# A change to a kernel

A Trainium2 kernel in raw Bass. Each change is traced through the code before it is run; then its result is given, and at the end why.

## The inputs

The reference program's inputs, by name, type and shape:

~~~text
x: float32 [32, 128, 144]
cond_1152: float32 [32, 144]
L0_cond_W_qkv: float32 [144, 432]
L0_cond_b_qkv: float32 [432]
L0_cond_W_proj: float32 [144, 144]
L0_cond_b_proj: float32 [144]
L0_cond_W_fc1: float32 [144, 576]
L0_cond_b_fc1: float32 [576]
L0_cond_W_fc2: float32 [576, 144]
L0_cond_b_fc2: float32 [144]
L0_cond_W_ada: float32 [144, 864]
L0_cond_b_ada: float32 [864]
L1_cond_w_adaln: float32 [144, 864]
L1_cond_b_adaln: float32 [864]
L1_cond_w_qkv: float32 [144, 432]
L1_cond_b_qkv: float32 [432]
L1_cond_w_proj: float32 [144, 144]
L1_cond_b_proj: float32 [144]
L1_cond_w_gate: float32 [144, 4]
L1_cond_w1: float32 [4, 144, 576]
L1_cond_b1: float32 [4, 576]
L1_cond_w2: float32 [4, 576, 144]
L1_cond_b2: float32 [4, 144]
L2_cond_ln1_w: float32 [144]
L2_cond_ln1_b: float32 [144]
L2_cond_wq: float32 [144, 144]
L2_cond_wk: float32 [144, 144]
L2_cond_wv: float32 [144, 144]
L2_cond_wo: float32 [144, 144]
L2_cond_wo_b: float32 [144]
L2_cond_ln2_w: float32 [144]
L2_cond_ln2_b: float32 [144]
L2_cond_fc1_w: float32 [144, 576]
L2_cond_fc1_b: float32 [576]
L2_cond_fc2_w: float32 [576, 144]
L2_cond_fc2_b: float32 [144]
L2_cond_ada_w: float32 [144, 864]
L2_cond_ada_b: float32 [864]
L3_cond_P: float32 [144, 64]
L3_cond_W: float32 [2016, 144]
L3_cond_b: float32 [2016]
~~~

## The kernel

This version passes the check below. Parts that the changes do not touch are left out, as marked.

~~~python
import numpy as np
import concourse.bass as bass
from concourse import mybir
from contextlib import ExitStack
F32 = mybir.dt.float32
F32R = mybir.dt.float32r
ALU = mybir.AluOpType
ACT = mybir.ActivationFunctionType
AX = mybir.AxisListType
NB, T, C = 32, 128, 144
NH, HD = 16, 9
LAYERS = 3
C0 = 128
C1 = C - C0 + 1
S3 = 3 * C1
XW = C0 + S3
G, HG, HP = 4, 4, 32
WQKV = 2 * G * 128 + C
WC = 3 * C
FF = 4 * C
NE = 4
# ... lines 22 to 24 left out
WM = (FF, NE * FF + NE, FF)
WMX = max(WM)
# ... lines 27 to 29 left out
MT = 4
NM = NB // MT
NP = NB // 2
NL = NP + MT // 2
# ... lines 34 to 38 left out
K_ID, K_MQ, K_MK, K_MH, K_MW, K_IOTA, K_EYE, K_SGN, K_LOW = 0, 128, 129, 130, 131, 132, 133, 197, 261
K_N = K_LOW + NE * NE
# ... lines 41 to 48 left out
def program(nc, d, out, gates_dram, skew_dram):
    ctx = ExitStack()
    with ctx:
# ... lines 52 to 56 left out
        K = sb("K", [128, K_N])
        ident = K[:, K_ID:K_ID + 128]
# ... lines 59 to 66 left out
        col1 = sb("col1", [S3, LAYERS, 4, NB])
# ... lines 68 to 70 left out
        Mhi, Mlo = sb("Mhi", [C0, WMX], F32R), sb("Mlo", [C0, WMX], F32R)
        MW3 = sb("MW3", [128, WMX], F32R)
# ... lines 73 to 78 left out
        hs = sb("hs", [S3, MT * 128])
        hshi = sb("hshi", [S3, MT * 128], F32R)
# ... lines 81 to 108 left out
        def raw(n):
            return BIG[:, RAW0:RAW0 + n], BIG[0:S3, RAW0 + n:RAW0 + 2 * n]
# ... lines 111 to 121 left out
        VG = 4
        VB = [sb(f"VB{n}", [128, VG * C]) for n in range(2)]
# ... lines 124 to 143 left out
        PS = [PSA[:, 0:512], PSA[:, 512:1024], PSB[:, 0:512], PSB[:, 512:1024]]
# ... lines 145 to 150 left out
        m_cast, m_split = sem("mlp_weights_cast"), sem("mlp_weights_split")
# ... lines 152 to 156 left out
        s_st0, s_var, s_ln = sem("first_stats"), sem("variance_ready"), sem("rstd_steps")
        xh_ready, xt_done = sem("xh_ready"), sem("xt_done")
# ... lines 159 to 191 left out
        def rstd_part(l, mlp, part):
            return 2 * (2 * l + mlp) + part
# ... lines 194 to 196 left out
        def n_batch(l, mlp):
            return (2 * l + mlp) * NB
        def n_gated(l, mlp):
            return (l + mlp + int(l == 2)) * NB
        def n_h(l, mlp):
            return l * (NP + NM + 1) + mlp * (NP + 1)
# ... lines 203 to 210 left out
        def qkv_bank(pn, s):
            return PS[3 if pn % NP == 0 and s else 4]
# ... lines 213 to 223 left out
        def _(sp):
            sp.dma_start(ctmp[:, 0, :], d["cond_t"][0:C0, :]).then_inc(ld_cond, 16)
            sp.dma_start(ctmp[0:C - C0, 1, :], d["cond_t"][C0:C, :]).then_inc(ld_cond, 16)
            sp.dma_start(K[:, :], d["consts"]).then_inc(ld_cond, 16)
# ... lines 228 to 233 left out
            def load_raw(name, n, s):
                wr, wr3 = raw(n)
                sp.dma_start(wr, d[name][0:C0, :]).then_inc(s, 16)
                for k in range(3):
                    load_rows(sp, wr3[k * C1:(k + 1) * C1, :], d[name], s)
# ... lines 239 to 253 left out
            sp.dma_start(lnc[0:S3, 4:8], d["ln_col"][C0:XW, :]).then_inc(ld_ln, 16)
# ... lines 255 to 258 left out
            for l in range(LAYERS):
                sp.wait_ge(a_split, 2 * l + 2)
                sp.wait_ge(s_cps, LAYERS)
                load_raw(f"wm{l}", WM[l], ld_wm)
# ... lines 263 to 268 left out
                def sp_step(b, u):
                    wait(sp, res_done, n_batch(l, 0) + b - 3)
                    sp.dma_start(gate[:, u, :], gates_dram[cut(b, 1), 2 * l * C:(2 * l + 1) * C]
                                 .broadcast_to([128, C])).then_inc(gate_ld[u], 16)
                def load_mlp_gate(m, par):
                    wait(sp, res_done, n_batch(l, 1) + MT * (m - 1) if m > 1 else n_batch(l, 0))
# ... lines 275 to 285 left out
                sp.wait_ge(m_split, 8 * (l + 1))
# ... lines 287 to 316 left out
        def _(dve):
# ... lines 318 to 348 left out
            def columns(l, ps):
                dve.wait_ge(s_ct, 1 if l == 0 else LAYERS)
                V.tensor_copy(col0[:, l, :, :], ps[:, 0:128].rearrange("p (k n) -> p k n", k=4))
                V.tensor_copy(col1[:, l, :, :], ps[0:S3, 128:256].rearrange("p (k n) -> p k n", k=4)).then_inc(s_cev, 1)
            def columns_rest():
# ... lines 354 to 358 left out
                for ph in range(2):
                    for t, rows, c in ((col0, C0, 0), (col1, S3, 4)):
                        b_ = lnc[0:rows, c + 2 * ph + 1:c + 2 * ph + 2]
                        last = V.scalar_tensor_tensor(t[0:rows, L2, 2 * ph, :], t[0:rows, L2, 2 * ph + 1, :], b_,
                                                      t[0:rows, L2, 2 * ph, :], ALU.mult, ALU.add)
                last.then_inc(s_cln, 1)
                dve.wait_ge(s_cln, 1)
                for ph in range(2):
                    for t, rows, c in ((col0, C0, 0), (col1, S3, 4)):
                        last = V.tensor_scalar(t[0:rows, L2, 2 * ph + 1, :], t[0:rows, L2, 2 * ph + 1, :],
                                               lnc[0:rows, c + 2 * ph:c + 2 * ph + 1], None, ALU.mult)
                last.then_inc(s_cln, 1)
            def qkv_split(l):
                wr, wr3 = raw(WQKV)
                dve.wait_ge(a_cast, 2 * l + 2)
                (qk, v), (qk3, v3) = compact(wr, C0), compact(wr3, S3)
                hi, lo, w3 = (t[:, 0:2 * C].rearrange("p (h w) -> p h w", w=HD) for t in (Ahi, Alo, AW3))
                V.tensor_tensor(lo, qk, hi.bitcast(F32), ALU.subtract)
                V.tensor_tensor(Alo[:, 2 * C:WC], v, Ahi[:, 2 * C:WC].bitcast(F32), ALU.subtract).then_inc(a_split, 1)
                m = K[0:S3, K_MW:K_MW + 1]
# ... lines 379 to 392 stand in the diff
                if k == 0:
                    dve.wait_ge(s_st0, n) if l + mlp == 0 else dve.wait_ge(res_done, n_batch(l, mlp) - NB + n)
                    V.tensor_tensor(mean[:, at], st6[:, at, 1], st6[:, at, 4], ALU.add)
                    V.tensor_tensor(rtmp[:, 0, at], st6[:, at, 1], st6[:, at, 4], ALU.subtract)
                    V.tensor_tensor(var[:, at], st6[:, at, 2], st6[:, at, 5], ALU.add).then_inc(s_var, 1)
                elif k == 1:
                    dve.wait_ge(s_var, 3 * r + 1)
                    V.tensor_scalar(mean[:, at], mean[:, at], 0.5, None, ALU.mult)
                    V.tensor_scalar(var[:, at], var[:, at], 1.0 / C, EPS[l], ALU.mult, ALU.add)
                    V.tensor_tensor(rtmp[:, 0, at], rtmp[:, 0, at], rtmp[:, 0, at], ALU.mult).then_inc(s_var, 1)
                elif k == 2:
                    dve.wait_ge(s_var, 3 * r + 2)
                    V.scalar_tensor_tensor(var[:, at], rtmp[:, 0, at], 0.25, var[:, at], ALU.mult, ALU.add).then_inc(s_var, 1)
                elif k == 3:
                    dve.wait_ge(s_var, 3 * r + 3)
                    bits = var[:, at].bitcast(mybir.dt.int32)
                    V.tensor_scalar(rtmp[:, 1, at].bitcast(mybir.dt.int32), bits, -0.5, float(RSQRT_BITS), ALU.mult, ALU.add)
                    V.tensor_scalar(var[:, at], var[:, at], -0.5, None, ALU.mult).then_inc(s_ln, 1)
                else:
                    y, new = rtmp[:, 1, at], rstd[:, at] if k == 12 else rtmp[:, 1, at]
                    dve.wait_ge(s_ln, 10 * r + k - 3)
                    if k % 3 == 1:
                        V.tensor_tensor(rtmp[:, 2, at], y, y, ALU.mult).then_inc(s_ln, 1)
                    elif k % 3 == 2:
                        V.tensor_tensor(rtmp[:, 2, at], rtmp[:, 2, at], var[:, at], ALU.mult).then_inc(s_ln, 1)
                    else:
                        V.scalar_tensor_tensor(new, rtmp[:, 2, at], 1.5, y, ALU.add, ALU.mult).then_inc(s_ln, 1)
            def deviations(l, mlp, part):
                for k in range(13):
                    deviation(l, mlp, part, k)
                dve.wait_ge(s_ln, 10 * rstd_part(l, mlp, part) + 10)
            def normalise(b, slot):
                mu, rs = mean[:, cut(b, 1)], rstd[:, cut(b, 1)]
                V.tensor_scalar(xh[:, slot, 0:C0], xb(b, 0, C0), mu, rs, ALU.subtract, ALU.mult)
                tail = xh[:, slot, C0:XW].rearrange("p (k c) -> p k c", k=3)[:, :, 0:C1 - 1]
                src = xb(b, C0, C).rearrange("p (o c) -> p o c", o=1).broadcast_to([128, 3, C1 - 1])
                V.tensor_scalar(tail, src, mu, rs, ALU.subtract, ALU.mult).then_inc(xh_ready, 1)
            def low_parts(par, n0, n1):
                V.tensor_tensor(hlo[:, par, n0:n1], hf[:, n0:n1], hhi[:, par, n0:n1].bitcast(F32), ALU.subtract)
                V.scalar_tensor_tensor(h3[0:S3, par, n0:n1], hshi[:, n0:n1].bitcast(F32), K[0:S3, K_MH:K_MH + 1], hs[:, n0:n1],
# ... lines 433 to 441 left out
            def attention(l):
                def h_second(P):
                    dve.wait_ge(hhi_ready, n_h(l, 0) + P + 1)
                    n0 = 256 * (P == NP + 1)
                    low_parts(0 if P >= NP else P % 2, n0, n0 + 256)
                def qk_low(pn, s):
                    dve.wait_ge(v_ev, 2 * pn + s + 1)
                    ps = qkv_bank(pn, s)[:, 0:2 * C].rearrange("p (k h w) -> p k h w", k=2, h=NH)
                    for k, at in ((0, 2 * HD), (1, HD)):
                        last = V.tensor_tensor(qt[:, s, k, :, at:at + HD], ps[:, k], qt[:, s, k, :, 0:HD].bitcast(F32), ALU.subtract)
# ... lines 452 to 457 left out
                def max_row(b, u):
                    dve.wait_ge(mt_done, NB * l + b + 1)
                    q = Q[:, u // 2, :, (u % 2) * 128:(u % 2) * 128 + 128]
                    V.tensor_tensor(q, q.bitcast(F32), PS[5][:, 0:128].rearrange("p (o n) -> p o n", o=1).broadcast_to([128, G, 128]),
                                    ALU.add).then_inc(mrow, 1)
                def back_heads(b):
                    rows = tail_bank(b)[:, 0:256].rearrange("p (s w) -> p s w", w=HP)[:, :, 0:2 * (HD + 1)]
                    return rows.rearrange("p s (j w) -> p s j w", j=2)
                def inverse_sums(b, u):
                    dve.wait_ge(otr_done, NB * l + b + 1)
                    V.reciprocal(rsum[:, u % 2, :].rearrange("p (s j) -> p s j", j=2), back_heads(b)[:, :, :, HD]).then_inc(rs_done, 1)
                def normalise_out(b, u):
                    dve.wait_ge(rs_done, NB * l + b + 1)
                    V.tensor_tensor(oq[:, u % 2, 0:C].rearrange("p (s j w) -> p s j w", j=2, w=HD),
                                    back_heads(b)[:, :, :, 0:HD],
                                    rsum[:, u % 2, :].rearrange("p (s j o) -> p s j o", j=2, o=1).broadcast_to([128, 8, 2, HD]),
# ... lines 474 to 480 stand in the diff
                        if dev:
                            deviation(*dev, k)
                    e, o = 2 * i, 2 * i + 1
                    if at(0):
                        row_max(e, 0)
                    step(0)
                    if 0 <= i + 1 < NL:
                        h_second(i + 1)
                    if stats:
                        first_stats(stats)
                    if late:
                        late(0)
                    step(1)
# ... lines 494 to 499 stand in the diff
                        late(1)
                    step(3)
                    if 0 <= o - 4 < NB:
                        inverse_sums(o - 4, o % 2)
                        normalise_out(o - 4, o % 2)
                    step(4)
                    if at(-1):
                        qk_low(NP * l + i + 1, 0)
                    step(5)
                    if at(0):
                        max_row(e, e % 4)
                    if late:
                        late(2)
                    step(6)
                    if 0 <= i + 2 < NL:
                        normalise((e + 4) % NB, e % 4)
# ... lines 516 to 519 left out
                    if late:
                        late(3)
# ... lines 522 to 533 left out
                        normalise_out(e - 2, e % 2)
                    step(12)
                    if at(0):
                        max_row(o, o % 4)
                    if 0 <= o - 4 < NB:
                        update(o - 4)
                    if at(-1):
                        qk_low(NP * l + i + 1, 1)
                    if dev:
                        dve.wait_ge(s_ln, 10 * rstd_part(*dev) + 10)
                def gated_at(b, u):
                    dve.wait_ge(y_done, NB * l + b + 1)
                    dve.wait_ge(gate_ld[u], 16 * (NB // 4 * l + b // 4 + 1))
                    gated(tail_bank(b)[:, 0:C], gate[:, u, :], b)
                def passage(rows, low):
                    b = NB - 4
# ... lines 550 to 555 stand in the diff
                    update(b + 1)
                    inverse_sums(b + 2, 0)
                    normalise_out(b + 2, 0)
                    inverse_sums(b + 3, 1)
                    normalise_out(b + 3, 1)
                    gated_at(b + 2, 2)
                    update(b + 2)
                    if l != 1:
                        rows(2, 0)
                        low(1, 1)
                    gated_at(b + 3, 3)
                    if l == 1:
                        low(1, 1)
                    update(b + 3)
                return pair, qk_low, h_second, passage
            def mlp(l, nxt):
# ... lines 572 to 580 left out
                def router(m, first):
# ... lines 582 to 590 left out
                    low = K[:, K_LOW:K_N].rearrange("p (o e j) -> p o e j", o=1, e=NE).broadcast_to([128, MT, NE, NE])
# ... lines 592 to 622 left out
                    V.tensor_tensor(df, m0, m1, ALU.subtract).then_inc(g_steps, 1)
                    V.tensor_tensor(t0, r0, r1, ALU.subtract)
                    V.tensor_tensor(t1, r0, r1, ALU.add).then_inc(g_steps, 1)
                cw = rt[:, 240:256]
                def exponent_start():
                    dve.wait_ge(sk_ld, 64)
                    dve.wait_ge(pv_done, 2 * NB)
                    sgn = K[:, K_SGN:K_SGN + RD].rearrange("p (o j) -> p o j", o=1).broadcast_to([128, NHALF, RD])
# ... lines 631 to 645 left out
                def exponent_out(k):
# ... lines 647 to 660 left out
                    elif k == 4:
# ... lines 662 to 665 left out
                        V.tensor_tensor(A, A2, A3, ALU.subtract).then_inc(r_ev, 1)
# ... lines 667 to 677 left out
                def expert_sums(m, e, batches, gate_par=None, gr=None):
                    if l != 1 and batches[0] == 0:
                        wait(dve, res_done, n_batch(l, 1) + MT * m)
# ... lines 681 to 705 left out
                def mlp_out(m, par, gr, part=range(MT)):
                    last_n = (n_unit(l) + EXPERTS[l] * (m + 1)) * MT
                    n0 = n_batch(l, 1) + MT * m
# ... lines 709 to 724 left out
                def mlp_step(m, par):
# ... lines 726 to 764 left out
                    next_low(NP * (l + 1), 0)
                    expert_sums(m, 2, range(1, 2))
                    next_low(NP * (l + 1), 1)
# ... lines 768 to 789 left out
                def dense_step(m, par):
                    gr_out = (m - 1) // 2
                    turned = l == LAYERS - 1 and m >= 2
                    if m == 0:
                        dve.wait_ge(pv_done, NB * (l + 1))
                        V.memset(hm[64:65, HM_SLOT[0][9], :], 1.0).then_inc(hm_ones, 1)
                        for k in range(4):
                            deviation(l, 1, 1, k)
                        return
                    if m == 1:
                        expert_sums(0, 0, range(1), 0, 0)
                        for k in range(4, 8):
                            deviation(l, 1, 1, k)
# ... lines 803 to 807 left out
                        for k in range(8, 13):
                            deviation(l, 1, 1, k)
# ... lines 810 to 812 left out
                        dve.wait_ge(s_ln, 10 * rstd_part(l, 1, 1) + 10)
# ... lines 814 to 845 left out
                    if m == 7 and nxt:
                        next_low(NP * (l + 1), 0)
                        next_low(NP * (l + 1), 1)
                return mlp_rows, mlp_low, mlp_step if l == 1 else dense_step, mlp_out
            attentions = [attention(l) for l in range(LAYERS)]
            for l in range(LAYERS):
                pair, passage = attentions[l][0], attentions[l][3]
                rows, low, step, mlp_out = mlp(l, attentions[l + 1] if l + 1 < LAYERS else None)
                if l == 0:
                    constant_parts()
                    first_stats(0)
                    columns(0, PS[1])
                    deviations(0, 0, 0)
                    pair(-2)
                    qkv_split(0)
                    dve.wait_ge(h3_set, 1)
                    pair(-1, stats=1)
                    V.memset(MW3[:, :].bitcast(F32), 0.0).then_inc(s_const, 1)
                    first_stats(2)
                    first_stats(3)
# ... lines 866 to 880 stand in the diff
                before = mlp_out
        @block.scalar
        def _(act):
            S = nc.scalar
            act.wait_ge(ld_cond, 48)
            S.activation(ctmp[:, 2, :], ctmp[:, 0, :], ACT.Exp, scale=-1.0).then_inc(s_e, 1)
            S.activation(ctmp[0:C - C0, 3, :], ctmp[0:C - C0, 1, :], ACT.Exp, scale=-1.0).then_inc(s_e, 1)
            wr, wr3 = raw(WQKV)
            act.dma_start(wr, d["wqkv0"][0:C0, :]).then_inc(ld_wq, 16)
            for k in range(3):
                load_rows(act, wr3[k * C1:(k + 1) * C1, :], d["wqkv0"], ld_wq)
            act.wait_ge(s_const, 2)
            def column_rows(l, ps):
                act.wait_ge(s_cps, l + 1)
                S.activation(crow[:, l, :], ps[:, 0:XW], ACT.Identity, bias=onec[:, 0:1]).then_inc(s_crow, 1)
            column_rows(0, PS[0])
            act.wait_ge(q_ps, 1)
            S.activation(QA[:, :], PS[6][:, 0:C], ACT.Copy).then_inc(q_at, 1)
            act.dma_start(AG0, d["ada_gate"][0:C0, :]).then_inc(ld_gw, 16)
            load_rows(act, AG1, d["ada_gate"], ld_gw)
# ... lines 901 to 914 stand in the diff
                wait(act, qkv_ps, NB * l)
                for t, (qk, v) in ((Ahi, compact(wr, C0)), (AW3[0:S3, :], compact(wr3, S3))):
                    S.activation(t[:, 0:2 * C].rearrange("p (h w) -> p h w", w=HD), qk, ACT.Copy)
                    S.activation(t[:, 2 * C:WC], v, ACT.Copy).then_inc(a_cast, 1)
            def setup_rest():
                act.wait_ge(s_cps, LAYERS)
                column_rows(1, PS[7][:, 0:XW])
                column_rows(2, PS[7][:, 256:256 + XW])
                act.wait_ge(s_gps, 1)
                S.activation(gate_rows, PS[6][:, 0:GT], ACT.Copy).then_inc(s_gev, 1)
            def skew_copies():
                act.wait_ge(sk_ps, 2)
                for h in range(2):
                    S.activation(SV[:, h * 512:(h + 1) * 512], PS[2 + h][:, :], ACT.Copy).then_inc(sk_ev, 1)
            def attention(l):
                def h_modulate(P):
                    act.wait_ge(xt_done, n_h(l, 0) + P + 1)
                    wait(act, h_ready, n_h(l, 0) + P)
                    n0, kind = 256 * (P == NP + 1), 2 * (P >= NP)
                    for s in range(2):
                        b = (2 * P + s) % NB
                        S.activation(hf[:, n0 + s * 128:n0 + (s + 1) * 128], PS[5][:, s * 128:(s + 1) * 128], ACT.Identity,
                                     scale=col0[:, l, kind + 1, b:b + 1], bias=col0[:, l, kind, b:b + 1])
                        last = S.activation(hs[:, n0 + s * 128:n0 + (s + 1) * 128], PS[5][0:S3, 256 + s * 128:256 + (s + 1) * 128],
                                            ACT.Identity, scale=col1[:, l, kind + 1, b:b + 1], bias=col1[:, l, kind, b:b + 1])
                    last.then_inc(hf_ready, 1)
                def h_high(P):
                    act.wait_ge(hf_ready, n_h(l, 0) + P + 1)
                    if P >= 2:
                        act.wait_ge(qkv_ps, 2 * (NP * l + min(P, NP) - 1))
                    else:
                        wait(act, f1_done, n_f1(l) - FTOT[l - 1] * (1 - P))
                    n0 = 256 * (P == NP + 1)
                    S.activation(hhi[:, 0 if P >= NP else P % 2, n0:n0 + 256], hf[:, n0:n0 + 256], ACT.Copy)
                    S.activation(hshi[:, n0:n0 + 256], hs[:, n0:n0 + 256], ACT.Copy).then_inc(hhi_ready, 1)
                def qkv_high(pn, s):
# ... lines 951 to 955 left out
                    if pn % NP == 0:
                        act.wait_ge(va_zero, 1) if l < 2 else act.wait_ge(va_set, 2)
                    src = ps[:, 0:2 * C].rearrange("p (k h w) -> p k h w", k=2, h=NH)
                    S.activation(qt[:, s, :, :, 0:HD], src, ACT.Copy).then_inc(qk_hi, 1)
                    S.activation(V_heads(n % 4), ps[:, 2 * C:WC].rearrange("p (j h w) -> p j h w", j=2, h=8), ACT.Copy)\
                        .then_inc(v_ev, 1)
                def qk_double(pn, s):
                    n = 2 * pn + s
                    act.wait_ge(qk_hi, n + 1)
                    S.activation(qt_dup[s], qt[:, s, :, :, 0:HD].bitcast(F32), ACT.Copy).then_inc(qk_dup, 1)
                def qk_copy(pn, j):
# ... lines 967 to 969 left out
                    S.activation((Q, KK)[j % 2][:, pn % 2, :, s * 128:(s + 1) * 128],
                                 turn_bank(pn, j)[:, :].rearrange("p (g n) -> p g n", g=G), ACT.Copy).then_inc(qk_rd, 1)
                def exps(b, u, a):
                    act.wait_ge(s2_done, 2 * (NB * l + b) + 2 - a)
                    if b == 0:
                        wait(act, f2_done, n_unit(l) * MT)
                    if l == 1 and b == 0:
                        act.wait_ge(sk_st, 64)
                    wait(act, pv_done, NB * l + b - 1)
                    S.activation(PT[:, u % 2, a, :], PSB[:, :], ACT.Exp, scale=float(HD) ** -0.5).then_inc(exp_done, 1)
                def out_copy(b, u):
                    n = NB * l + b
                    act.wait_ge(pv_done, n + 1)
                    wait(act, otr_done, n - 1)
                    S.activation(OTs[:, u % 2, :], PS[6][:, 0:256], ACT.Copy).then_inc(ot_ev, 1)
                def oT_copy(b, u):
                    n = NB * l + b
                    act.wait_ge(ot2_done, n + 1)
# ... lines 988 to 994 stand in the diff
                    last = 0 <= o - 2 < NB
                    if 0 <= i + 1 < NL:
                        h_high(i + 1)
                    if at(0):
                        qk_double(pn, 1)
                    if rest:
                        rest()
                    if at(2):
                        oT_copy(e - 4, e % 2)
                    if last:
                        exps(o - 2, o % 2, 1)
                    if at(0):
                        qk_copy(pn, 2)
                    if at(1):
# ... lines 1009 to 1014 stand in the diff
                    if last:
                        exps(o - 2, o % 2, 0)
                    if 0 <= o - 4 < NB:
                        oT_copy(o - 4, o % 2)
                    if at(-1):
                        qk_copy(pn + 1, 0)
                    if at(0):
                        exps(e, e % 2, 1)
                    if at(-1):
                        qk_copy(pn + 1, 1)
                    if 0 <= i + 2 < NL:
                        h_modulate(i + 2)
                    if last:
                        out_copy(o - 2, o % 2)
                    if at(0):
                        exps(e, e % 2, 0)
                    if at(-1):
                        qkv_high(pn + 1, 1)
                def passage(gelus, modulate, cast):
                    b = NB - 4
                    h_high(NL - 1)
# ... lines 1036 to 1048 left out
                    cast(1, 1)
                return pair, h_modulate, h_high, qkv_high, qk_double, qk_copy, passage
            def mlp(l, nxt):
                if nxt:
                    next_pair, next_modulate, next_high, next_qkv_high, next_double, next_copy, next_passage = nxt
                def next_first():
                    for s in range(2):
                        next_qkv_high(NP * (l + 1), s)
                    next_double(NP * (l + 1), 0)
                    for j in range(2):
                        next_copy(NP * (l + 1), j)
                    next_modulate(1)
                gelu = ACT.Gelu if l == 2 else ACT.Gelu_apprx_tanh
                def mlp_modulate(m, part=range(MT)):
# ... lines 1063 to 1065 left out
                    for s in part:
                        b, at = MT * m + s, slice(s * 128, (s + 1) * 128)
                        S.activation(hf[:, at], PS[5][:, at], ACT.Identity,
                                     scale=col0[:, l, 3, cut(b, 1)], bias=col0[:, l, 2, cut(b, 1)])
                        last = S.activation(hs[:, at], PS[4][0:S3, at], ACT.Identity,
# ... lines 1071 to 1073 left out
                def mlp_cast_h(m, par):
                    act.wait_ge(hf_ready, n_h(l, 1) + m + 1)
                    wait(act, f1_done, n_f1(l) + FTOT[l] * (m - 1))
                    S.activation(hhi[:, par, :], hf[:, :], ACT.Copy)
                    S.activation(hshi[:, :], hs[:, :], ACT.Copy).then_inc(hhi_ready, 1)
# ... lines 1079 to 1081 left out
                def gelus(m, par, e, part=None):
                    j0 = sum(FTILES[l][:e])
                    for j in range(j0, j0 + FTILES[l][e]) if part is None else part:
# ... lines 1085 to 1092 left out
                        S.activation(hm[0:rows, slot, :], PS[(par * FTOT[l] + j) % 2][0:rows, :], gelu).then_inc(gelu_done, 1)
                def mlp_step(m, par):
# ... lines 1095 to 1099 left out
                    S.activation(logits, PS[2][0:NE, :], ACT.Copy).then_inc(g_row, 1)
# ... lines 1101 to 1103 left out
                    S.activation(rt[:, 236:240], rt[:, 232:236], ACT.Tanh).then_inc(g_th, 1)
# ... lines 1105 to 1115 left out
                def x_copy(q):
# ... lines 1117 to 1119 left out
                    S.activation(xT0[:, at:at + 512], PS[2][:, :], ACT.Copy)
                    S.activation(xT1[:, at:at + 512], PS[3][:, :], ACT.Copy).then_inc(t_ev, 1)
                def zr_copy(q):
                    act.wait_ge(yy_ps, q + 1)
                    wait(act, o_ps, 2 * (q - 1))
                    S.activation(ys[0:RD, (q % 2) * 256:(q % 2 + 1) * 256], PS[2][0:RD, 0:256], ACT.Copy).then_inc(yy_ev, 1)
# ... lines 1126 to 1150 left out
                    gelus(m, par, 0, range(2 if m else 4, FT))
                    if m == 0:
                        mlp_high(2, 0)
                    if m == 2 and nxt:
                        qkv_cast(l + 1)
                    if m + 1 == NM and l == 0:
                        skew_copies()
                    if m + 1 == NM and nxt:
                        next_first()
                return gelus, mlp_modulate, mlp_cast_h, (dense_step, mlp_step, last_step)[l]
            attentions = [attention(l) for l in range(LAYERS)]
            qkv_cast(0)
            for l in range(LAYERS):
                pair = attentions[l][0]
                gelus, modulate, cast, step = mlp(l, attentions[l + 1] if l + 1 < LAYERS else None)
                if l == 0:
# ... lines 1167 to 1175 stand in the diff
        @block.tensor
        def _(pe):
            mm = nc.tensor.matmul
            def column_products(l, ps):
                for src, s, first in ((AC0, sc0, True), (AC1, sc1, False)):
                    for kind in range(4):
                        last = mm(ps[kind * NB:(kind + 1) * NB, 0:XW], s[:, :], src[l][:, kind * XW:(kind + 1) * XW],
                                  start=first, stop=not first)
                last.then_inc(s_cps, 1)
            def columns_turn(l, ps):
                pe.wait_ge(s_crow, l + 1)
                nc.tensor.transpose(ps[:, 0:128], crow[:, l, 0:C0], ident)
                nc.tensor.transpose(ps[0:S3, 128:256], crow[:, l, C0:XW], ident).then_inc(s_ct, 1)
            def gate_products():
                pe.wait_ge(ld_gw, 48)
                for src, s, first in ((AG0, sc0, True), (AG1, sc1, False)):
# ... lines 1192 to 1203 left out
            def keep_warm(bank, n):
                for _ in range(n):
                    mm(bank[:, 0:256], ident, K[:, 0:256], start=True, stop=True)
            pe.wait_ge(ld_cond, 48)
            pe.wait_ge(s_silu, 4)
            pe.wait_ge(ld_ada0, 48)
            column_products(0, PS[0])
            pe.wait_ge(q_ld, 64)
            nc.tensor.transpose(PS[6][:, 0:C0], QP[:, 0, :], ident)
            nc.tensor.transpose(PS[6][:, C0:C], QP[0:C - C0, 1, :], ident[0:C - C0, 0:C - C0]).then_inc(q_ps, 1)
            columns_turn(0, PS[1])
            keep_warm(PS[2], 5)
            def split_product(o, weights, w, par, n0, n, weights_moving=False):
                high, low, stacked = weights
                pairs = ((high[:, w], hhi[:, par, n0:n0 + n]), (low[:, w], hhi[:, par, n0:n0 + n]),
                         (high[:, w], hlo[:, par, n0:n0 + n]), (stacked[:, w], h3[:, par, n0:n0 + n]))
                for k, (a, b) in enumerate(pairs):
                    if weights_moving:
                        a, b = b, a
                    last = mm(o, a, b, start=(k == 0), stop=(k == 3))
                return last
            def attention(l):
                def turn(P, par):
                    pe.wait_ge(xh_ready, n_batch(l, 0) + 2 * P + (4 if P == NL - 1 else 2))
                    if P < 2:
                        wait(pe, hf_ready, n_h(l, 0) + P)
                    else:
                        pe.wait_ge(mrow, NB * l + 2 * P - 3)
                    for s in range(2):
                        slot = 2 * par + s
                        nc.tensor.transpose(PS[5][:, s * 128:(s + 1) * 128], xh[:, slot, 0:C0], ident)
                        last = nc.tensor.transpose(PS[5][0:S3, 256 + s * 128:256 + (s + 1) * 128], xh[:, slot, C0:XW], ident)
                    last.then_inc(xt_done, 1)
                def qkv_product(P, s):
                    pn = NP * l + P
                    pe.wait_ge(h_ready, n_h(l, 0) + P + 1)
                    if P:
                        pe.wait_ge(qk_rd, 4 * pn - 1 + 3 * s)
                    else:
                        wait(pe, qk_rd, 4 * pn)
                        pe.wait_ge(a_split, 2 * l + 2)
                        if l == 1 and s == 1:
                            pe.wait_ge(sk_ev, 2)
                    split_product(qkv_bank(pn, s)[:, 0:WC], (Ahi, Alo, AW3), slice(0, WC), P % 2, s * 128, 128,
                                  weights_moving=True).then_inc(qkv_ps, 1)
                def qk_turned(P, j):
                    pn, s = NP * l + P, j // 2
# ... lines 1251 to 1254 left out
                    elif j == 3:
                        pe.wait_ge(mrow, NB * l + 2 * P) if P else pe.wait_ge(hf_ready, n_h(l, 0) + 2)
# ... lines 1257 to 1260 left out
                def scores(b1, b2, a):
                    if b1 is not None:
                        wait(pe, max_done, 2 * (NB * l + b1) + a)
                    if b2 is not None:
                        pe.wait_ge(mrow, NB * l + b2 + 1)
                        wait(pe, exp_done, 2 * (NB * l + b2) + a)
                    for g in range(G):
                        for r in range(2):
                            if b1 is not None:
# ... lines 1270 to 1274 left out
                            if b2 is not None:
# ... lines 1276 to 1296 left out
                def max_turn(b):
                    pe.wait_ge(max_done, 2 * (NB * l + b + 1))
                    if b % 2 == 0:
                        pe.wait_ge(qk_rd, 4 * (NP * l + b // 2 + 1))
# ... lines 1301 to 1321 left out
                def pair(i):
# ... lines 1323 to 1331 left out
                    if now:
                        pe.wait_ge(qk_rd, 4 * (NP * l + i) + 2)
# ... lines 1334 to 1336 left out
                    if i == 0:
                        keep_warm(PS[2], 3)
# ... lines 1339 to 1344 left out
                    if i == 0 and l == 0:
                        keep_warm(PS[2], 5)
# ... lines 1347 to 1349 left out
                    elif i == NP - 1:
                        pe.wait_ge(qk_rd, 4 * (NP * l + i) + 3)
                        keep_warm(PS[4], 3)
# ... lines 1353 to 1358 left out
                    if 0 <= o - 4 < NB:
                        out_turn(o - 4, o % 2)
                    if i == 0:
                        keep_warm(PS[2], 2)
                    if at(-1):
                        qk_turned(i + 1, 0)
                    elif i == NP - 1:
                        keep_warm(PS[4], 2)
                    if now:
                        pe.wait_ge(qk_rd, 4 * (NP * l + i + 1))
                        scores(o, e, 0)
                    if 0 <= o - 4 < NB:
                        project(o - 4, o % 2)
                    if at(-1):
                        qk_turned(i + 1, 1)
                    elif i == NP - 1:
# ... lines 1375 to 1380 stand in the diff
                        pv(o - 2, (o - 2) % 4, 0)
                    if at(1):
                        out_back(e - 2, e % 2)
                    if at(-1):
                        qkv_product(i + 1, 1)
                    elif i == NP - 1:
                        keep_warm(PS[4], 3)
                    if now:
                        max_turn(o)
                def passage(first, turn_rows):
                    b = NB - 4
                    pv(b + 2, 2, 1)
                    out_turn(b, 0)
                    scores(None, b + 3, 0)
                    pv(b + 2, 2, 0)
                    project(b, 0)
                    scores(None, b + 3, 1)
                    turn_rows(1, 1)
                    out_back(b + 1, 1)
                    pe.wait_ge(m_split, 8 * (l + 1))
                    pe.wait_ge(h_ready, n_h(l, 0) + NL)
# ... lines 1402 to 1418 left out
                return pair, turn, qkv_product, qk_turned, passage
            def mlp(l, nxt):
                if nxt:
                    next_pair, next_turn, next_product, next_qk, next_passage = nxt
                def turn_rows(m, par):
                    pe.wait_ge(xh_ready, n_batch(l, 1) + MT * (m + 1))
                    pe.wait_ge(hf_ready, n_h(l, 1) + m)
                    if m == 1:
                        pe.wait_ge(mrow, NB * (l + 1))
                        pe.wait_ge(qk_rd, 4 * NP * (l + 1))
                    for s in range(MT):
                        slot = MT * par + s
                        nc.tensor.transpose(PS[5][:, s * 128:(s + 1) * 128], xh[:, slot, 0:C0], ident)
                        last = nc.tensor.transpose(PS[4][0:S3, s * 128:(s + 1) * 128], xh[:, slot, C0:XW], ident)
                    last.then_inc(xt_done, 1)
                def first(m, par, e, part=None):
                    j0 = sum(FTILES[l][:e])
                    for j in range(j0, j0 + FTILES[l][e]) if part is None else (j0 + part,):
# ... lines 1437 to 1440 left out
                        split_product(PS[(par * FTOT[l] + j) % 2][0:rows, :], (Mhi, Mlo, MW3), slice(w0, w0 + rows), par, 0, 512)\
# ... lines 1442 to 1463 left out
                def router(m, par):
                    if m > 1:
                        pe.wait_ge(r_ev, 6 if m == 2 else n_exp(min(3 * (m - 1) - 1, 4 + 2 * SQUARINGS) - 1))
                    split_product(PS[2][0:NE, :], (Mhi, Mlo, MW3), slice(NE * FF, WM[1]), par, 0, 512).then_inc(g_tp, 1)
# ... lines 1468 to 1472 left out
                def second(m, par, e, part=None):
                    t0 = (9 * e) // 2
                    pe.wait_ge(gelu_done, n_f1(l) + FTOT[l] * m + min(t0 + FT, FTOT[l]))
                    for s in range(MT) if part is None else (part,):
# ... lines 1477 to 1530 left out
                def x_turn(q):
                    pe.wait_ge(res_done, n_batch(l, 1) + MT * (q + 1))
# ... lines 1533 to 1568 left out
                def dense_step(m, par):
# ... lines 1570 to 1575 left out
                    for k in range(FT):
# ... lines 1577 to 1584 left out
                        if turned:
# ... lines 1586 to 1593 left out
                            if m > NM and 1 < k < 4 or m == NM and k == 4:
                                keep_warm(PS[0], 3)
# ... lines 1596 to 1606 left out
            for l in range(LAYERS):
                pair = attentions[l][0]
                first, turn_rows, step = mlp(l, attentions[l + 1] if l + 1 < LAYERS else None)
                if l == 0:
                    pair(-2)
                    keep_warm(PS[2], 4)
                    pair(-1)
                    pe.wait_ge(ld_ada, 96)
                    column_products(1, PS[7][:, 0:XW])
                    column_products(2, PS[7][:, 256:256 + XW])
                    gate_products()
                for i in range(NP):
                    if i == 0:
                        pe.wait_ge(va_zero, 2)
                        pe.wait_ge(va_set, 1 if l < 2 else 3)
                        wait(pe, gelu_done, n_f1(l))
                    if i == 1:
                        pe.wait_ge(ld_wp, 288 * (l + 1))
                        wait(pe, acc_done, n_unit(l) * MT)
                    pair(i)
                    if l == 0 and i == 0:
# ... lines 1628 to 1633 stand in the diff
                for m in range(NM + (1, 0, 2)[l]):
                    step(m, m % 2)
        @block.gpsimd
        def _(pool):
            R = nc.gpsimd
            for k in range(2):
                pool.dma_start(QP[:, 0, k * RD:(k + 1) * RD], d["P"][0:C0, :]).then_inc(q_ld, 16)
                pool.dma_start(QP[0:C - C0, 1, k * RD:(k + 1) * RD], d["P"][C0:C, :]).then_inc(q_ld, 16)
            R.memset(UT[:, RD:C], 0.0)
            R.memset(qc[:, 0:1], 0.5)
            R.memset(qc[:, 1:2], -1.0).then_inc(q_step, 1)
            pool.wait_ge(ld_cond, 48)
            R.tensor_scalar(UT[:, 0:RD], K[:, K_SGN:K_SGN + RD], 0.0, None, ALU.is_equal).then_inc(q_step, 1)
            R.memset(h3[:, :, :].bitcast(F32), 0.0).then_inc(h3_set, 1)
            R.memset(qt[:, :, :, :, :].bitcast(F32), 0.0).then_inc(qt_set, 1)
            R.memset(VA[:, :, :, :], 0.0).then_inc(va_zero, 1)
            pool.wait_ge(qt_set, 1)
# ... lines 1651 to 1682 left out
            def reflect(k):
                v = QB[k % 2]
                pivot, below = v[:, k:k + 1], K[:, K_SGN + k:K_SGN + k + 1]
# ... lines 1686 to 1702 left out
                link(R.tensor_tensor(QA[:, k + 1:C], QA[:, k + 1:C], qupd[:, k + 1:C], ALU.subtract))
# ... lines 1704 to 1712 left out
            def unreflect(k, v):
# ... lines 1714 to 1716 left out
                link(R.tensor_tensor(UT[:, k:C], UT[:, k:C], qupd[:, k:C], ALU.subtract))
# ... lines 1718 to 1720 left out
            for g in reversed(range(NG)):
                vb, k0 = VB[g % 2], g * VG
                pool.wait_ge(v_ld[g % 2], 16 * ((NG - 1 - g) // 2 + 1))
                link(R.tensor_copy(vb[:, k0:k0 + (VG - 1) * (C + 1) + 1:C + 1], qdiag[:, k0:k0 + VG]))
                for j in reversed(range(VG)):
                    unreflect(k0 + j, vb[:, j * C:(j + 1) * C])
# ... lines 1727 to 1737 left out
def _constants():
# ... lines 1739 to 1743 left out
    k[:, K_MH] = -((p >= 2 * C1) & (p < S3)).astype(np.float32)
    k[:, K_MW] = -((p >= C1) & (p < 2 * C1)).astype(np.float32)
# ... lines 1746 to 1751 left out
def _layout(a):
# ... lines 1753 to 1757 left out
    for w, b in ada:
        wb = np.concatenate([w, b[None]], 0).reshape(C + 1, 6, C)
        gates += [wb[:, 2], wb[:, 5]]
        for kind in (0, 1, 3, 4):
            t = z((C + 1, 3, C1), np.float32)
            t[:, :, :C - C0] = wb[:, kind, None, C0:]
            cols += [wb[:, kind, :C0], t.reshape(C + 1, S3)]
# ... lines 1765 to 1796 left out
        at = (e % 2) * 64
# ... lines 1798 to 1806 left out
    r["P"] = a["L3_cond_P"]
# ... lines 1808 to 1822 left out
~~~

## The check

Each version is built for the chip and then run in the instruction-level simulator with its race detector on. The run must end, and the outputs must be finite and agree with the reference within bounds. A version can fail by a data race, a semaphore race, a deadlock, NaN or inf, wrong values, a read of memory that it has not written, or a refusal by the build. The simulator fills memory that was never written with NaN and refuses most reads of bytes that still belong to an earlier tile. The race detector takes semaphore waits and drains, with what follows from them, as order. Queue order serves between TensorE's matmuls and transposes, except in the row-tile case below; on another engine it does not order a compute instruction's write after an earlier compute instruction's read, whatever the distance. It also counts as data races, when nothing orders them, two engines on one PSUM bank and 32-partition quadrant, reads included; two matmuls from different row tiles of one tiling mode into one bank and quadrant; and two Pool instructions in which different Q7 cores both read or both write the same 16 partitions, the cores being counted from each operand's start partition. A wait on an engine's compute instruction covers its earlier compute instructions. Most reads of SBUF or PSUM bytes last written under another tensor's name are refused, padding included.

## Change 1, to the kernel above

~~~diff
--- before.py
+++ after.py
@@ -379,14 +379,16 @@
                 V.scalar_tensor_tensor(w3[0:S3], w3[0:S3].bitcast(F32), m, qk3, ALU.mult, ALU.add)
                 V.scalar_tensor_tensor(AW3[0:S3, 2 * C:WC], AW3[0:S3, 2 * C:WC].bitcast(F32), m, v3, ALU.mult, ALU.add)\
                     .then_inc(a_split, 1)
-            def mlp_split(l, q):
-                n = WM[l]
+            def mlp_split(l, n8):
+                q, n = n8 // 2, WM[l]
                 wr, wr3 = raw(n)
                 at = slice(q * n // 4, (q + 1) * n // 4)
-                dve.wait_ge(m_cast, 2 * (4 * l + q + 1))
-                V.tensor_tensor(Mlo[:, at], wr[:, at], Mhi[:, at].bitcast(F32), ALU.subtract).then_inc(m_split, 1)
-                V.scalar_tensor_tensor(MW3[0:S3, at], MW3[0:S3, at].bitcast(F32), K[0:S3, K_MW:K_MW + 1], wr3[:, at],
-                                       ALU.mult, ALU.add).then_inc(m_split, 1)
+                dve.wait_ge(m_cast, 8 * l + n8 + 1)
+                if n8 % 2 == 0:
+                    V.tensor_tensor(Mlo[:, at], wr[:, at], Mhi[:, at].bitcast(F32), ALU.subtract).then_inc(m_split, 1)
+                else:
+                    V.scalar_tensor_tensor(MW3[0:S3, at], MW3[0:S3, at].bitcast(F32), K[0:S3, K_MW:K_MW + 1], wr3[:, at],
+                                           ALU.mult, ALU.add).then_inc(m_split, 1)
             def deviation(l, mlp, part, k):
                 r = rstd_part(l, mlp, part)
                 n, at = rstd_batches(l, mlp, part)
@@ -474,7 +476,7 @@
                                     ALU.mult).then_inc(norm_done, 1)
                 def update(b):
                     added(n_gated(l, 0) + b, n_batch(l, 0) + b, b)
-                def pair(i, dev=None, stats=None, late=None):
+                def pair(i, dev=None, stats=None, late=None, devs=None, split=None):
                     def at(lag):
                         return 0 <= i - lag < NB // 2
                     def step(k):
@@ -494,6 +496,13 @@
                     if at(2):
                         gated_at(e - 4, e % 4)
                     step(2)
+                    if split is not None:
+                        mlp_split(l, split)
+                    if devs:
+                        for k in range(*devs[3]):
+                            deviation(*devs[:3], k)
+                        if devs[3][1] == 13:
+                            dve.wait_ge(s_ln, 10 * rstd_part(*devs[:3]) + 10)
                     if at(0):
                         row_max(e, 1)
                     if late:
@@ -550,6 +559,7 @@
                     h_second(NL - 1)
                     gated_at(b, 0)
                     update(b)
+                    rows(1, 1, range(2, MT))
                     inverse_sums(b + 1, 1)
                     normalise_out(b + 1, 1)
                     gated_at(b + 1, 1)
@@ -866,15 +876,16 @@
                 def late(s):
                     before(NM - 1, (NM - 1) % 2, (NM - 1) // 2, range(s, s + 1))
                 for i in range(NP):
-                    pair(i, late=late if l == 2 and i == 0 else None, dev=(l, 0, 1) if i == 1 else (l, 1, 0) if i == 11 else None)
+                    k0 = i - 1 if l and 1 <= i < 5 else i - 10
+                    devs = (l, int(i >= 10), int(i < 10), (0, 4, 7, 10, 13)[k0:k0 + 2]) if 0 <= k0 < 4 else None
+                    pair(i, late=late if l == 2 and i == 0 else None, dev=(l, 0, 1) if i == 1 and l == 0 else None,
+                         devs=devs, split=i - 3 if 3 <= i < 11 else None)
                     if l == 0 and i == 0:
                         columns_rest()
                     if l != 1 and i == 0:
                         V.memset(hm[64:65, HM_SLOT[0][4], :], 1.0).then_inc(hm_ones, 1)
-                    if i in (3, 4, 5, 6):
-                        mlp_split(l, i - 3)
-                    if i >= NP - 2:
-                        rows(1, 1, range(2 * (i - NP + 2), 2 * (i - NP + 3)))
+                    if i == NP - 1:
+                        rows(1, 1, range(2))
                 passage(rows, low)
                 for m in range(NM + (1, 0, 2)[l]):
                     step(m, m % 2)
@@ -901,14 +912,16 @@
             for l in (1, 2):
                 act.dma_start(AC0[l], d["ada_col"][0:C0, l * AC:(l + 1) * AC]).then_inc(ld_ada, 16)
                 load_rows(act, AC1[l], d["ada_col"][:, l * AC:(l + 1) * AC], ld_ada)
-            def mlp_cast(l, q):
-                n = WM[l]
+            def mlp_cast(l, n8):
+                q, n = n8 // 2, WM[l]
                 wr, wr3 = raw(n)
                 at = slice(q * n // 4, (q + 1) * n // 4)
                 act.wait_ge(ld_wm, 112 * (l + 1))
                 act.wait_ge(s_const, 3)
-                S.activation(Mhi[:, at], wr[:, at], ACT.Copy).then_inc(m_cast, 1)
-                S.activation(MW3[0:S3, at], wr3[:, at], ACT.Copy).then_inc(m_cast, 1)
+                if n8 % 2 == 0:
+                    S.activation(Mhi[:, at], wr[:, at], ACT.Copy).then_inc(m_cast, 1)
+                else:
+                    S.activation(MW3[0:S3, at], wr3[:, at], ACT.Copy).then_inc(m_cast, 1)
             def qkv_cast(l):
                 wr, wr3 = raw(WQKV)
                 act.wait_ge(ld_wq, 112 * (l + 1))
@@ -988,7 +1001,7 @@
                     wait(act, y_done, n - 1)
                     S.activation(oT[:, u % 2, 0:128], tail_bank(b)[:, 0:128], ACT.Copy)
                     S.activation(oT[0:C1, u % 2, 128:256], tail_bank(b)[0:C1, 128:256], ACT.Copy).then_inc(oT_ev, 1)
-                def pair(i, rest=None):
+                def pair(i, rest=None, cast=None):
                     def at(lag):
                         return 0 <= i - lag < NB // 2
                     e, o, pn = 2 * i, 2 * i + 1, NP * l + i
@@ -1009,6 +1022,8 @@
                         out_copy(e - 2, e % 2)
                     if at(0):
                         qk_copy(pn, 3)
+                    if cast is not None:
+                        mlp_cast(l, cast)
                     if at(-1):
                         qkv_high(pn + 1, 0)
                         qk_double(pn + 1, 0)
@@ -1167,9 +1182,7 @@
                     pair(-2)
                     pair(-1)
                 for i in range(NP):
-                    pair(i, rest=setup_rest if l == 0 and i == 0 else None)
-                    if i in (2, 3, 4, 5):
-                        mlp_cast(l, i - 2)
+                    pair(i, rest=setup_rest if l == 0 and i == 0 else None, cast=i - 2 if 2 <= i < 10 else None)
                 attentions[l][6](gelus, modulate, cast)
                 for m in range(NM + 2 * (l == LAYERS - 1)):
                     step(m, m % 2)
@@ -1375,6 +1388,8 @@
                         keep_warm(PS[4], 2)
                     if 0 <= i + 2 < NL:
                         turn(i + 2, i % 2)
+                    if i == 0:
+                        keep_warm(PS[6][:, 256:512], 4)
                     if now:
                         scores(o, e, 1)
                     if before:
@@ -1628,6 +1643,7 @@
                         pe.wait_ge(s_crow, LAYERS)
                         columns_turn(1, PS[7][:, 0:256])
                         columns_turn(2, PS[7][:, 256:512])
+                        keep_warm(PS[6][:, 256:512], 7)
                         pe.wait_ge(s_cev, LAYERS)
                 attentions[l][4](first, turn_rows)
                 pe.wait_ge(ld_w2, (16, 48, 64)[l])
~~~

### Trace

1. Hunks in order.
 - DVE `mlp_split(l, n8)`: eight pieces, waits `m_cast`, increments `m_split`; touches Mlo, MW3 and raw BIG.
 - DVE `pair`: new arguments `devs` and `split`, run after `step(2)`.
 - DVE `passage`: gains `rows(1, 1, range(2, MT))` after `update(b)`.
 - DVE main loop: deviations spread over pairs 1-4 (l>0) and 10-13. Splits run at pairs 3-10. `rows(1, 1, range(2))` runs only after pair 15.
 - ACT `mlp_cast(l, n8)`: eight pieces at pairs 2-9, inside the pair.
 - PE: `keep_warm(PS[6][:, 256:512], 4)` in pair 0 after `turn(2)`, and 7 more after `columns_turn(2, ...)` at l=0.

2. Cast and split values. Cast n8 is the increment to 8l+n8+1, and split n8 waits `8 * l + n8 + 1`. n8=0: Mhi quarter 0, value 1. n8=1: MW3 quarter 0, value 2. n8=7: MW3 quarter 3, value 8. Even pieces read Mhi, odd ones MW3, and each is the piece just cast. All quarters are covered, and the total is 8 per layer, as `m_split, 8 * (l + 1)` expects.

3. Can split and cast lock each other? DVE pair 3 wants piece 0, cast in ACT pair 2 after `qk_copy(pn, 3)`. DVE pair 10 wants piece 7, cast in ACT pair 9. The cast is always one pair earlier, and ACT there needs nothing from DVE's next pair. SP waits for `m_split` at layer level; the lines just before that wait are left out, so whether SP still owes gate loads there cannot be seen.

4. Deviation slices. l=1, i=1: k0=0, (l,0,1), range(0,4). i=4: k0=3, `[3:5]` = (10,13), then the wait for `s_ln`. i=10: (l,1,0), range(0,4); i=13: range(10,13). At l=0, i=1: k0=-9, so devs is None and the old `dev` runs. All 13 steps run once, in order. `rstd_batches` is left out. The second-round `normalise(0)` comes at i=14 ((28+4)%32), after the end at i=13. For i=10, batches 0..15 have been updated by the end of pair 9 (o-4=15); whether n exceeds 16 is not printed.

5. Does keep-warm on PS[6] collide? At l=0, ACT reads PS[6] in `setup_rest`, which precedes `qk_copy(0, 3)`. PE passed `pe.wait_ge(qk_rd, 4 * (NP * l + i + 1))` = 4 before the new matmuls, so that read is complete. `out_copy` starts at pair 1. At l=2, `late(0..2)` precede `normalise(4)` on DVE, and `turn(2)` waits for xh_ready at +6, which covers them. `late(3)` comes after the printed normalise; its bank is not printed, so only a question remains there. `start=True` clears has_written in that bank, but no group printed is open there during pair 0.

6. The moved rows change the order of `xh_ready` increments. Each `normalise` adds 1. Relative to n_batch(l,0), the pairs -2 and -1 give 4, and each pair i adds two (e+4, o+4), so after pair i the count is 2i+6 with no rows. After pair 13 it is 32, after pair 14 it is 34.
 Before the change: pair 14 gives 34, `rows(1, 1, range(0, 2))` 36, pair 15's normalise of batches 2 and 3 gives 38, rows(2,4) gives 40. This agrees with `turn_rows(1, 1)`: n_batch(l,1)+8 = 32+8 = 40, and confirms one increment per row.

7. Which wait knew about the inserted two? In `turn`: `pe.wait_ge(xh_ready, n_batch(l, 0) + 2 * P + (4 if P == NL - 1 else 2))`. NL = 16+2 = 18, so P=17 waits for 34+4 = 38. P=16 waits for 34. The diff does not touch this line.
 After the change: pair 14 gives 34; inside pair 15 the normalises of batches 2 and 3 give 36; `rows(1, 1, range(2))` would give 38 only after `pair(15)` returns on DVE.

8. Can DVE finish pair 15 while PE waits in `turn(17)`? PE pair 15 runs `turn(i + 2, i % 2)` with i+2=17<18, then `scores(o, e, 1)`, and last `max_turn(o)` with o=31. DVE pair 15, after its normalises, reaches `if at(0): max_row(o, o % 4)`, which waits `mt_done, NB * l + b + 1` = 32 at l=0. The 32nd turn is `max_turn(31)`, behind `turn(17)` on PE's in-order queue. PE waits for 38 with the count at 36; the two missing increments lie behind DVE's wait for mt_done 32. That is a cycle.

9. Is there another source of the two increments? The main loop's `rows` at i=14 is removed, and the other moved half sits in `passage`, later still. The new `devs` and `split` calls increment only s_var, s_ln and m_split. The second-round normalises are already counted in the 36. Nothing closes the gap.

10. Could an earlier fault come first? The split, cast and l=0 keep-warm steps close. The deviation bounds and SP order rest on lines left out. The PS[6] question at l=2 lies after layer 0. The cycle of step 8 occurs at l=0, pair 15, on every schedule. The forecast is therefore a hang: PE in `turn(17)` at xh_ready 38, DVE in `max_row(31)` at mt_done 32, caused by the stale `4 if P == NL - 1`.

Verdict before the run: it deadlocks (chance of passing: 3 in 100).

### Result

The version deadlocked.

~~~text
DeadlockException: Deadlock detected!
simulate(): machine quiescent with 10 timeline(s) still parked — deadlock:
  Core 0: PE waits for DVE, DVE waits for PE.
  The program has branches, so an instruction said to be still to come may never run.
  Core 0: PE is stuck at I-12320 (EventSemaphore, just before kernel.py:1247): xh_ready (Sem132) is 36 and must be >= 38. DVE I-1654 (TensorScalarPtr, kernel.py:431) would add 1, but comes 8 instructions after I-1641, where DVE is stuck; 155 more instructions would add to it.
  Core 0: DVE is stuck at I-1641 (TensorReduce, kernel.py:457): s1_done (Sem148) is 63 and must be >= 64. PE I-12342 (Matmult, kernel.py:1284) would add 1, but comes 20 instructions after I-12320, where PE is stuck; 128 more instructions would add to it.
  Core 0: SP is stuck at I-26134 (FusedRegOps, just before kernel.py:271): res_done (Sem164) is 27 and must be >= 28. DVE I-1652 (BNStats, kernel.py:443) would add 1, but comes 6 instructions after I-1641, where DVE is stuck; 140 more instructions would add to it.
  Core 0: ACT is stuck at I-6232 (EventSemaphore, just before kernel.py:949): xt_done (Sem133) is 17 and must be >= 18. PE I-12324 (Matmult, kernel.py:1248
~~~

## Trying a fix

Steps 6 to 8 found the stale bound: PE needs xh_ready 38 in turn(17), and DVE has made 36. DVE stops earlier than forecast, at a TensorReduce needing s1_done 64. The bound must drop the two moved increments; the 40 in turn_rows(1, 1) still holds.

~~~diff
--- before.py
+++ after.py
@@ -1238,5 +1238,5 @@
             def attention(l):
                 def turn(P, par):
-                    pe.wait_ge(xh_ready, n_batch(l, 0) + 2 * P + (4 if P == NL - 1 else 2))
+                    pe.wait_ge(xh_ready, n_batch(l, 0) + 2 * P + 2)
                     if P < 2:
                         wait(pe, hf_ready, n_h(l, 0) + P)
~~~

With P = 17 the wait becomes 36, exactly the normalises through pair 15, so turn(17) can run and the scores DVE needs follow. Slots 2 and 3 are then written, and both halves of the moved rows lie before PE's wait for 40. The remaining risks were hidden by the hang: the split deviations at layers 1 and 2, and the new PS[6] matmuls beside late(3) at layer 2. They weigh little against the closed count. Chance of passing: 85 in 100.

The patched version passed the check.

The run confirms that a wait for 36 ends the hang and that all three layers then pass in the simulator; the patched version was not run on a chip. The patch cures the fault. It adds no order and gives up no part of the change: the rows stay after pair 15 and in `passage`. The spread deviations, the split pieces and the `PS[6]` matmuls passed only together, so no run tests one alone.

## Why change 1 failed

A wait for a count may ask only for increments that can be made without the waiting engine's later work. Before the change, the two rows after pair 14 on DVE supplied the extra increments ahead of the last `turn`. A chip would hang too (not run): the Trainium skill's hang guide names unsatisfiable semaphore waits as a cause.

The trace in hindsight. The forecast of a hang was right, and steps 6 and 7 decided it. Step 8 is false where it says that DVE reaches the wait "`mt_done, NB * l + b + 1` = 32", and step 10 repeats it with "DVE in `max_row(31)` at mt_done 32": DVE stops earlier, at a TensorReduce, likely the second `row_max` of batch 31, whose body is left out. The cycle and its cause are the same. The patched version settles for this check the doubts that rested on left-out lines: the SP order in step 3, the bound n in step 4 and the bank of `late(3)` in step 5.

To carry over. When instructions that increment a counting semaphore are moved, recount every absolute wait on that semaphore, special cases for the last trip included, and check that the increments still needed do not sit behind work the waiting engine has yet to issue.
